# A first hand-synchronised pre-norm GNN layer: layer norm and batch norm, sorted-edge softmax aggregation by chunks, and a windowed MLP

A Trainium2 kernel in raw Bass, reviewed for correctness before it was run.

## The reference

~~~python
import numpy as np
import jax
import jax.numpy as jnp
def _softmax(x, axis=-1):
    return jax.nn.softmax(x, axis=axis)
def _gelu(x):
    return jax.nn.gelu(x, approximate=True)
def _silu(x):
    return jax.nn.silu(x)
def _sigmoid(x):
    return jax.nn.sigmoid(x)
def _layernorm(x, axis=-1, eps=1e-05):
    m = jnp.mean(x, axis=axis, keepdims=True)
    v = jnp.var(x, axis=axis, keepdims=True)
    return (x - m) / jnp.sqrt(v + eps)
def _scatter_add(tgt, idx, src, axis=0):
    return tgt.at[idx].add(src)
def _segment_sum(src, seg, n):
    return jax.ops.segment_sum(src, seg, n)
kernel_name = 'mk_gnn_preln_d1_gnn_r8_282afd'
def setup_inputs(seed: int=0):
    np.random.seed(seed)
    _w = jnp.asarray
    def _rec_inputs():
        import jax
        import jax.numpy as jnp
        _gk = jax.random.key(seed)
        x = -0.000202 + 1 * jax.random.normal(jax.random.fold_in(_gk, 1), (6250, 128), jnp.float32)
        _s = jax.random.randint(jax.random.fold_in(_gk, 2), (50000,), 0, 6250, jnp.int32)
        _d = jax.random.randint(jax.random.fold_in(_gk, 3), (50000,), 0, 6250, jnp.int32)
        _loop = jnp.arange(6250, dtype=jnp.int32)
        src = jnp.concatenate([_s, _d, _loop])
        dst = jnp.concatenate([_d, _s, _loop])
        _o = jnp.argsort(dst, stable=True)
        src = src[_o]
        dst = dst[_o]
        edge_attr_128 = -5.16925e-05 + 1.00005 * jax.random.normal(jax.random.fold_in(_gk, 11), (106250, 128), jnp.float32)
        return (x, src, dst, edge_attr_128)
    x, src, dst, edge_attr_128 = _rec_inputs()
    def _L0_gnn_setup():
        import jax, jax.numpy as jnp
        import numpy as np
        N, E, H = (6250, 100000, 128)
        EPS = 1e-07
        BN_EPS = 1e-05
        LN_EPS = 1e-05
        key = jax.random.key(seed)
        ks = jax.random.split(key, 12)
        return dict(h=jax.random.normal(ks[0], (N, H), jnp.float32), edge_index=jax.random.randint(ks[1], (2, E), 0, N, dtype=jnp.int32), edge_attr=jax.random.normal(ks[2], (E, H), jnp.float32), bn_weight=1.0 + 0.1 * jax.random.normal(ks[3], (H,), jnp.float32), bn_bias=0.1 * jax.random.normal(ks[4], (H,), jnp.float32), bn_mean=0.1 * jax.random.normal(ks[5], (H,), jnp.float32), bn_var=jax.random.uniform(ks[6], (H,), jnp.float32, 0.5, 1.5), t=jnp.array(1.0, jnp.float32), W1=jax.random.normal(ks[7], (H, 2 * H), jnp.float32) / np.float32(np.sqrt(H)), b1=jnp.zeros((2 * H,), jnp.float32), ln_weight=jnp.ones((2 * H,), jnp.float32), ln_bias=jnp.zeros((2 * H,), jnp.float32), W2=jax.random.normal(ks[8], (2 * H, H), jnp.float32) / np.float32(np.sqrt(2 * H)), b2=jnp.zeros((H,), jnp.float32))
    _L0_gnn_all = _L0_gnn_setup()
    _L0_gnn_in = {k: v for k, v in _L0_gnn_all.items() if k in ('bn_weight', 'bn_bias', 'bn_mean', 'bn_var', 't', 'W1', 'b1', 'ln_weight', 'ln_bias', 'W2', 'b2')}
    del _L0_gnn_all
    return {'x': x, 'src': src, 'dst': dst, 'edge_attr_128': edge_attr_128, 'L0_gnn_bn_weight': _L0_gnn_in['bn_weight'], 'L0_gnn_bn_bias': _L0_gnn_in['bn_bias'], 'L0_gnn_bn_mean': _L0_gnn_in['bn_mean'], 'L0_gnn_bn_var': _L0_gnn_in['bn_var'], 'L0_gnn_t': _L0_gnn_in['t'], 'L0_gnn_W1': _L0_gnn_in['W1'], 'L0_gnn_b1': _L0_gnn_in['b1'], 'L0_gnn_ln_weight': _L0_gnn_in['ln_weight'], 'L0_gnn_ln_bias': _L0_gnn_in['ln_bias'], 'L0_gnn_W2': _L0_gnn_in['W2'], 'L0_gnn_b2': _L0_gnn_in['b2']}
def reference(x, src, dst, edge_attr_128, L0_gnn_bn_weight, L0_gnn_bn_bias, L0_gnn_bn_mean, L0_gnn_bn_var, L0_gnn_t, L0_gnn_W1, L0_gnn_b1, L0_gnn_ln_weight, L0_gnn_ln_bias, L0_gnn_W2, L0_gnn_b2):
    import jax
    import jax.numpy as jnp
    def _L0_gnn_ref(h, edge_index, edge_attr, bn_weight, bn_bias, bn_mean, bn_var, t, W1, b1, ln_weight, ln_bias, W2, b2):
        import jax, jax.numpy as jnp
        import numpy as np
        N, E, H = (6250, 100000, 128)
        EPS = 1e-07
        BN_EPS = 1e-05
        LN_EPS = 1e-05
        x = h
        hn = (x - bn_mean) * jax.lax.rsqrt(bn_var + BN_EPS) * bn_weight + bn_bias
        hn = jax.nn.relu(hn)
        src, dst = (edge_index[0], edge_index[1])
        msg = jax.nn.relu(hn[src] + edge_attr) + EPS
        logits = msg * t
        seg_max = jax.ops.segment_max(jax.lax.stop_gradient(logits), dst, num_segments=N)
        seg_max = jnp.where(jnp.isfinite(seg_max), seg_max, 0.0)
        ex = jnp.exp(logits - seg_max[dst])
        denom = jax.ops.segment_sum(ex, dst, num_segments=N)
        alpha = ex / (denom[dst] + 1e-16)
        agg = jax.ops.segment_sum(msg * alpha, dst, num_segments=N)
        out = agg + hn
        y = out @ W1 + b1
        mu = y.mean(-1, keepdims=True)
        var = ((y - mu) ** 2).mean(-1, keepdims=True)
        y = (y - mu) * jax.lax.rsqrt(var + LN_EPS) * ln_weight + ln_bias
        y = jax.nn.relu(y)
        y = y @ W2 + b2
        return x + y
    edge_index = jnp.stack([src, dst])
    h = jnp.maximum(_layernorm(x, axis=-1), 0.0)
    x = x + _L0_gnn_ref(h, edge_index, edge_attr_128, L0_gnn_bn_weight, L0_gnn_bn_bias, L0_gnn_bn_mean, L0_gnn_bn_var, L0_gnn_t, L0_gnn_W1, L0_gnn_b1, L0_gnn_ln_weight, L0_gnn_ln_bias, L0_gnn_W2, L0_gnn_b2)
    return x
_drawn_inputs = setup_inputs
def setup_inputs(seed=0):
    import zlib
    import numpy as np
    out = dict(_drawn_inputs(seed))
    spreads = {'L0_gnn_b1': (0.0, 0.385),
     'L0_gnn_ln_weight': (1.0, 0.2),
     'L0_gnn_ln_bias': (0.0, 0.1),
     'L0_gnn_b2': (0.0, 0.1)}
    factors = {}
    for name, (base, spread) in spreads.items():
        noise = np.random.default_rng([zlib.crc32(name.encode()), seed]).standard_normal(out[name].shape)
        drawn = base * np.exp(spread * noise) if base else spread * noise
        out[name] = jnp.asarray(drawn.astype(out[name].dtype))
    for name, factor in factors.items():
        out[name] = (out[name] * factor).astype(out[name].dtype)
    return out
~~~

## The kernel

A first version; none has passed the check yet.

The kernel computes the whole layer in one program with explicit semaphores on five instruction streams. It normalises x into h and hn, then walks the dst-sorted edges in 64 chunks of 1664. Each chunk gathers hn rows onto edge_attr with an accumulating DMA, finds per-segment maxima with a forward and a backward min/max scan, and sums through one-hot matmuls into a 128-node window of an on-chip table. An exponential factor rescales the one segment that a chunk shares with its predecessor. A final loop over 49 node windows forms the aggregate, adds hn, runs the MLP and adds x + h.

~~~python
import concourse.bass as bass
from concourse import mybir
from contextlib import ExitStack
FP32 = mybir.dt.float32
BF16 = mybir.dt.bfloat16
I32 = mybir.dt.int32
ALU = mybir.AluOpType
ACT = mybir.ActivationFunctionType
AX = mybir.AxisListType
P = 128
N = 6250
E = 106250
H = 128
H2 = 2 * H
T = 13
CE = T * P
K = -(-E // CE)
EP = K * CE
SLOTS = 4
NB = 8
RB = EP // P // NB
NW = 6250 + P
BIG = 1.5e38
SMEPS = 1e-7
BNEPS = 1e-5
LNEPS = 1e-5
def build(nc, x, src, dst, ea, bn_w, bn_b, bn_m, bn_v, t_in, W1, b1, ln_w, ln_b, W2, b2, out):
    hn_dram = nc.dram_tensor("hn_rows", (N, H), FP32).ap()
    xh_dram = nc.dram_tensor("xh_rows", (N, H), FP32).ap()
    cap_dram = nc.dram_tensor("cap_row", (EP + 1,), BF16).ap()
    ctx = ExitStack()
    with ctx:
        def sb(name, shape, dt=FP32):
            return ctx.enter_context(nc.sbuf_tensor(name, shape, dt))
        def sem(name):
            return ctx.enter_context(nc.semaphore(name))
        ident = sb("ident", [P, P])
        iota = sb("iota", [P, P])
        ones_row = sb("ones_row", [1, P])
        ones_row16 = sb("ones_row16", [1, P], BF16)
        ones_col = sb("ones_col", [P, 1])
        bnp = sb("bnp", [P, 4, H])
        bnA = sb("bnA", [P, H])
        bnB = sb("bnB", [P, H])
        tcol = sb("tcol", [P, 1])
        w1s = sb("w1s", [P, H2])
        w2s = sb("w2s", [P, 2, H])
        b1s = sb("b1s", [1, H2])
        b2s = sb("b2s", [1, H])
        lncol = sb("lncol", [P, 2, 2])
        capw = sb("capw", [RB, NB, P], BF16)
        cap0w = sb("cap0w", [1, 1], BF16)
        srcT = sb("srcT", [P, K * T])
        dstT = sb("dstT", [P, K * T])
        dl = sb("dl", [P, K, T])
        nbf = sb("nbf", [P, K])
        nbi = sb("nbi", [1, K], I32)
        gidx = sb("gidx", [P, SLOTS, T], I32)
        S = sb("S", [P, SLOTS, T, H])
        capr = sb("capr", [1, SLOTS, CE + 1], BF16)
        cap = sb("cap", [P, 2, CE + 1], BF16)
        zT = sb("zT", [P, 2, CE])
        Mf = sb("Mf", [P, 2, CE])
        Mb = sb("Mb", [P, 2, CE])
        ex = sb("ex", [P, 2, T, H])
        OH = sb("OH", [P, 2, T, P])
        def early(t, a):
            return t[0:RB, :, :, :].rearrange("r a j c -> r (a j c)")[:, 0:a * NB * P]
        idx_i = early(ex, 3).bitcast(I32).rearrange("r (a b p) -> r a b p", a=3, b=NB)
        idx_f = early(OH, 3).rearrange("r (a b p) -> r a b p", a=3, b=NB)
        cmp_f = early(ex, 1).rearrange("r (b p) -> r b p", b=NB)
        carry = sb("carry", [P, SLOTS, 2])
        fac = sb("fac", [P, SLOTS])
        tab = sb("tab", [P, 2, NW])
        xw = sb("xw", [P, H])
        hw = sb("hw", [P, H])
        oT = sb("oT", [P, 4, P])
        st = sb("st", [P, 6])
        xst = sb("xst", [P, 13, 6])
        xmv = sb("xmv", [P, 4, 13, 2])
        xrs = sb("xrs", [P, 4, 13])
        xnm = sb("xnm", [P, 4, 13])
        mv = sb("mv", [P, 8])
        yn = sb("yn", [P, H2])
        h2 = sb("h2", [P, 2, P])
        res = sb("res", [P, H])
        def pb(name):
            return ctx.enter_context(nc.psum_tensor(name, [P, 512], FP32))
        ping = [pb("ping0"), pb("ping1")]
        MT = ctx.enter_context(nc.psum_tensor("MT", [P, 2048], FP32))
        DN = pb("DN")
        PM = pb("PM")
        s_turn_sp = sem("sync_waited")
        s_turn_gp = sem("gpsimd_waited")
        s_turn_dve = sem("vector_waited")
        s_idx = sem("idx_rows_loaded")
        s_bn = sem("bn_loaded")
        s_x = [sem(f"x_piece_loaded{q}") for q in range(4)]
        s_xvar = sem("x_variance_ready")
        s_xsd = sem("x_std_ready")
        s_xsc = sem("x_scale_ready")
        s_h = sem("h_piece_ready")
        s_xh = sem("x_plus_h_ready")
        s_xhp = [sem(f"x_plus_h_stored{q}") for q in range(4)]
        s_par = sem("mlp_params_loaded")
        s_hnw = sem("hn_rows_stored")
        s_capw = sem("cap_row_stored")
        s_const = sem("constants_ready")
        s_dve = sem("dve_steps")
        s_act = sem("act_steps")
        s_std = sem("bn_std_ready")
        s_ab = sem("bn_affine_ready")
        s_abT = sem("bn_affine_transposed")
        s_abc = sem("bn_columns_ready")
        s_aff = sem("hn_affine_done")
        s_hn = sem("hn_piece_ready")
        s_hnp = sem("hn_stored")
        s_if = sem("idx_float_ready")
        s_capc = sem("cap_rows_ready")
        s_iT = sem("idx_transposed")
        s_iTc = sem("idx_transposes_copied")
        s_nbp = sem("window_bases_broadcast")
        s_nb = sem("window_bases_ready")
        s_ea = [sem(f"edge_attr_loaded{q}") for q in range(SLOTS)]
        s_tail = sem("edge_attr_tail_loaded")
        s_capr = [sem(f"cap_loaded{q}") for q in range(SLOTS)]
        s_gi = sem("gather_idx_ready")
        s_g = [sem(f"gathered{q}") for q in range(SLOTS)]
        s_relu = sem("relu_done")
        s_unit = sem("psum_unit_ready")
        s_evac = sem("psum_unit_evacuated")
        s_fwd = sem("forward_max_done")
        s_scan = sem("scans_done")
        s_cm = sem("carry_min_done")
        s_gap = sem("carry_gap_ready")
        s_mT = sem("max_transposed")
        s_d = sem("logit_gap_ready")
        s_fac = sem("carry_factor_ready")
        s_exp = sem("exp_done")
        s_p = sem("weighted_msg_ready")
        s_sum = sem("sums_ready")
        s_mrg = sem("chunk_merged")
        s_tab0 = sem("tables_cleared")
        s_xw = sem("x_window_loaded")
        s_xT = sem("x_window_transposed")
        s_hT = sem("hn_window_ready")
        s_o = sem("mlp_input_ready")
        s_y = sem("hidden_ready")
        s_var = sem("ln_stats_ready")
        s_sd = sem("ln_std_ready")
        s_nrm = sem("ln_scale_ready")
        s_yn = sem("hidden_normalised")
        s_yT = sem("hidden_transposed")
        s_h2 = sem("hidden_activated")
        s_o2 = sem("mlp_output_ready")
        s_res = sem("result_ready")
        s_out = sem("result_stored")
        XQ, XJ = 4, 12
        XT = N - XQ * XJ * P
        tiles = [XJ, XJ, XJ, XJ + 1]
        xq = [S[:, q, 0:tiles[q], :] for q in range(XQ)]
        hbuf = (Mf[:, 0, :], Mf[:, 1, :], Mb[:, 0, :], Mb[:, 1, :])
        hq = [hbuf[q][:, 0:tiles[q] * H].rearrange("p (j c) -> p j c", c=H) for q in range(XQ)]
        def piece(rows, q):
            return rows[0:XQ * XJ * P, :].rearrange("(p q j) c -> q p j c", p=P, q=XQ)[q]
        WT = -(-N // P)
        def window(m):
            return m * P if not isinstance(m, int) or m < WT - 1 else N - P
        block = ctx.enter_context(nc.Block())
        @block.sync
        def _(sp):
            FULL = (NB - 1) * RB * P
            last_rows = (E - FULL) // P
            sp.wait_ge(s_const, 1)
            for a, (arr, o) in enumerate(((src, 0), (dst, 0), (dst, 1))):
                sp.dma_start(idx_i[:, a, 0:NB - 1, :],
                             arr[o:o + FULL].rearrange("(b r p) -> r b p", b=NB - 1, r=RB)).then_inc(s_idx, 16)
                sp.dma_start(idx_i[0:last_rows, a, NB - 1, :],
                             arr[FULL + o:FULL + o + last_rows * P].rearrange("(r p) -> r p", p=P)).then_inc(s_idx, 16)
                rest = E - FULL - last_rows * P - o
                sp.dma_start(idx_i[last_rows:last_rows + 1, a, NB - 1, 0:rest],
                             arr[E - rest:E].rearrange("(a n) -> a n", a=1)).then_inc(s_idx, 16)
            for q in range(XQ):
                sp.dma_start(xq[q][:, 0:XJ, :], piece(x, q)).then_inc(s_x[q], 16)
            sp.dma_start(xq[XQ - 1][0:XT, XJ, :], x[N - XT:N, :]).then_inc(s_x[XQ - 1], 16)
            sp.dma_start(xq[XQ - 1][XT:P, XJ, :], x[0:P - XT, :]).then_inc(s_x[XQ - 1], 16)
            for i, v in enumerate((bn_w, bn_b, bn_m, bn_v)):
                sp.dma_start(bnp[:, i, :], v.rearrange("(a n) -> a n", a=1).to_broadcast([P, H])).then_inc(s_bn, 16)
            for q in range(XQ):
                sp.wait_ge(s_xh, q + 1)
                sp.dma_start(piece(xh_dram, q), xq[q][:, 0:XJ, :]).then_inc(s_xhp[q], 16)
                if q == XQ - 1:
                    sp.dma_start(xh_dram[N - XT:N, :], xq[q][0:XT, XJ, :]).then_inc(s_xhp[q], 16)
                sp.wait_ge(s_hn, q + 1)
                sp.dma_start(piece(hn_dram, q), hq[q][:, 0:XJ, :]).then_inc(s_hnp, 16)
                if q == XQ - 1:
                    sp.dma_start(hn_dram[N - XT:N, :], hq[q][0:XT, XJ, :]).then_inc(s_hnp, 16)
            sp.wait_ge(s_capc, 1)
            for b in range(NB):
                sp.dma_start(cap_dram[1 + b * RB * P:1 + (b + 1) * RB * P].rearrange("(r p) -> r p", p=P),
                             capw[:, b, :]).then_inc(s_capw, 16)
            sp.dma_start(cap_dram[0:1].rearrange("(a n) -> a n", a=1), cap0w[:, :]).then_inc(s_capw, 16)
            with nc.allow_non_contiguous_dma(reason="small parameter columns"):
                sp.dma_start(tcol[:, :], t_in.rearrange("(a n) -> a n", a=1).to_broadcast([P, 1])).then_inc(s_par, 16)
                sp.dma_start(lncol[:, 0, :], ln_w.rearrange("(h c) -> c h", c=H)).then_inc(s_par, 16)
                sp.dma_start(lncol[:, 1, :], ln_b.rearrange("(h c) -> c h", c=H)).then_inc(s_par, 16)
            sp.dma_start(w1s[:, :], W1).then_inc(s_par, 16)
            sp.dma_start(w2s[:, :, :], W2.rearrange("(h p) n -> p h n", p=P)).then_inc(s_par, 16)
            sp.dma_start(b1s[:, :], b1.rearrange("(a n) -> a n", a=1)).then_inc(s_par, 16)
            sp.dma_start(b2s[:, :], b2.rearrange("(a n) -> a n", a=1)).then_inc(s_par, 16)
            sp.wait_ge(s_capw, 16 * (NB + 1))
            def load(k, slot, first):
                if first:
                    sp.wait_ge(s_xhp[slot], 16 if slot < XQ - 1 else 32)
                else:
                    sp.wait_ge(s_sum, k - SLOTS + 1)
                    sp.sem_inc(s_turn_sp, 1)
                if isinstance(k, int) and k == K - 1:
                    full = (E - k * CE) // P
                    rest = E - k * CE - full * P
                    sp.dma_start(S[:, slot, 0:full, :],
                                 ea[k * CE:k * CE + full * P, :].rearrange("(j p) c -> p j c", p=P)).then_inc(s_tail, 16)
                    sp.dma_start(S[0:rest, slot, full, :], ea[E - rest:E, :]).then_inc(s_tail, 16)
                    sp.dma_start(S[rest:P, slot, full, :], ea[0:P - rest, :]).then_inc(s_tail, 16)
                    for j in range(full + 1, T):
                        sp.dma_start(S[:, slot, j, :], ea[0:P, :]).then_inc(s_tail, 16)
                else:
                    sp.dma_start(S[:, slot, :, :],
                                 ea[bass.ds(k * CE, CE), :].rearrange("(j p) c -> p j c", p=P)).then_inc(s_ea[slot], 16)
                sp.dma_start(capr[0:1, slot, :],
                             cap_dram[bass.ds(k * CE, CE + 1)].rearrange("(a n) -> a n", a=1)).then_inc(s_capr[slot], 16)
            for k in range(SLOTS):
                load(k, k, True)
            with sp.Fori(1, K // SLOTS - 1) as i:
                for u in range(SLOTS):
                    load(i * SLOTS + u, u, False)
            for k in range(K - SLOTS, K):
                load(k, k % SLOTS, False)
            def mlp(m):
                wb = window(m)
                if not isinstance(m, int) or m > 0:
                    sp.wait_ge(s_res, m)
                    sp.sem_inc(s_turn_sp, 1)
                sp.dma_start(xw[:, :], xh_dram[bass.ds(wb, P), :]).then_inc(s_xw, 16)
                sp.dma_start(hw[:, :], hn_dram[bass.ds(wb, P), :]).then_inc(s_xw, 16)
                sp.wait_ge(s_res, m + 1)
                sp.sem_inc(s_turn_sp, 1)
                sp.dma_start(out[bass.ds(wb, P), :], res[:, :]).then_inc(s_out, 16)
                sp.wait_ge(s_out, (m + 1) * 16)
                sp.sem_inc(s_turn_sp, 1)
            for m in range(1):
                mlp(m)
            with sp.Fori(1, WT - 1) as m:
                mlp(m)
            mlp(WT - 1)
        @block.gpsimd
        def _(gp):
            gp.memset(idx_i[:, 0, NB - 1, :], 0)
            gp.memset(idx_i[:, 1:3, NB - 1, :], N).then_inc(s_const, 1)
            gp.memset(ident[:, :], 0.0).then_inc(s_const, 1)
            gp.wait_ge(s_const, 2)
            gp.affine_select(out=ident[:, :], in_=ident[:, :], compare_op=ALU.not_equal, fill=1.0, base=0,
                             pattern=[[-1, P]], channel_multiplier=1).then_inc(s_const, 1)
            gp.iota(iota[:, :], [[1, P]], base=0, channel_multiplier=0,
                    allow_small_or_imprecise_dtypes=True).then_inc(s_const, 1)
            gp.memset(ones_row[:, :], 1.0)
            gp.memset(ones_row16[:, :], 1.0)
            gp.memset(cap0w[:, :], -BIG)
            gp.memset(ones_col[:, :], 1.0).then_inc(s_const, 1)
            gp.memset(tab[:, :, :], 0.0).then_inc(s_tab0, 1)
            for q in range(XQ):
                gp.wait_ge(s_h, q + 1)
                gp.tensor_tensor(xq[q], xq[q], hq[q], ALU.add).then_inc(s_xh, 1)
            gp.wait_ge(s_hnp, 16 * (XQ + 1))
            def gather(k, slot):
                gp.wait_ge(s_gi, k + 1)
                if isinstance(k, int) and k == K - 1:
                    gp.wait_ge(s_tail, 16 * (3 + T - 1 - (E - k * CE) // P))
                else:
                    gp.wait_ge(s_ea[slot], (k // SLOTS + 1) * 16 if isinstance(k, int) else (k - slot) * (16 // SLOTS) + 16)
                gp.sem_inc(s_turn_gp, 1)
                for j in range(T):
                    gp.indirect_dma_start(S[:, slot, j, :], None, hn_dram[:, :],
                                          bass.IndirectOffsetOnAxis(ap=gidx[:, slot, j:j + 1], axis=0),
                                          compute_op=ALU.add).then_inc(s_g[slot], 16)
            for k in range(SLOTS):
                gather(k, k)
            with gp.Fori(1, K // SLOTS - 1) as i:
                for u in range(SLOTS):
                    gather(i * SLOTS + u, u)
            for k in range(K - SLOTS, K):
                gather(k, k % SLOTS)
        @block.scalar
        def _(act):
            act.wait_ge(s_std, 1)
            act.activation(bnp[:, 3, :], bnp[:, 3, :], ACT.Sqrt).then_inc(s_std, 1)
            def normalise(q):
                act.wait_ge(s_xvar, q + 1)
                act.activation(xrs[:, q, :], xmv[:, q, :, 1], ACT.Sqrt).then_inc(s_xsd, 1)
                act.wait_ge(s_xsc, q + 1)
                for j in range(tiles[q]):
                    ins = act.activation(hq[q][:, j, :], xq[q][:, j, :], ACT.Relu,
                                         bias=xnm[:, q, j:j + 1], scale=xrs[:, q, j:j + 1])
                ins.then_inc(s_h, 1)
            def relu_hn(q):
                act.wait_ge(s_aff, q + 1)
                act.activation(hq[q], hq[q], ACT.Relu).then_inc(s_hn, 1)
            normalise(0)
            for q in range(1, XQ):
                normalise(q)
                relu_hn(q - 1)
            relu_hn(XQ - 1)
            act.wait_ge(s_iTc, 2)
            for k in range(SLOTS):
                act.activation(gidx[:, k, :], srcT[:, k * T:(k + 1) * T], ACT.Copy).then_inc(s_gi, 1)
            act.wait_ge(s_par, 16 * 7)
            def stage1(k, slot, par, early):
                def runs(v):
                    return (v // SLOTS) if isinstance(v, int) else None
                rounds = (k // SLOTS + 1) * T * 16 if isinstance(k, int) else (k - slot) * (T * 16 // SLOTS) + T * 16
                act.wait_ge(s_g[slot], rounds)
                act.activation(S[:, slot, :, :], S[:, slot, :, :], ACT.Relu).then_inc(s_relu, 1)
                if not (isinstance(k, int) and k >= K - SLOTS):
                    act.activation(gidx[:, slot, :], srcT[:, bass.ds((k + SLOTS) * T, T)], ACT.Copy).then_inc(s_gi, 1)
                if not early:
                    act.wait_ge(s_scan, k - 1)
                    act.wait_ge(s_gap, k - 1)
                for u in range(8):
                    g = u // 2
                    n = min(512, CE + 1 - 512 * g) if u % 2 == 0 else min(512, CE - 512 * g)
                    act.wait_ge(s_unit, k * 8 + u + 1)
                    if u % 2 == 0:
                        act.activation(cap[:, par, 512 * g:512 * g + n], ping[0][:, 0:n], ACT.Copy).then_inc(s_evac, 1)
                    else:
                        act.activation(zT[:, par, 512 * g:512 * g + n], ping[1][:, 0:n], ACT.Copy,
                                       scale=tcol[:, 0:1]).then_inc(s_evac, 1)
            def stage2(k, slot, par):
                act.wait_ge(s_gap, k + 1)
                act.activation(fac[:, slot:slot + 1], carry[:, slot, 1:2], ACT.Exp).then_inc(s_fac, 1)
                act.wait_ge(s_d, k + 1)
                act.activation(ex[:, par, :, :], ex[:, par, :, :], ACT.Exp).then_inc(s_exp, 1)
            for k in range(SLOTS):
                stage1(k, k, k % 2, k < 2)
                if k:
                    stage2(k - 1, k - 1, (k - 1) % 2)
            with act.Fori(1, K // SLOTS - 1) as i:
                for u in range(SLOTS):
                    stage1(i * SLOTS + u, u, u % 2, False)
                    stage2(i * SLOTS + u - 1, (u - 1) % SLOTS, (u - 1) % 2)
            for k in range(K - SLOTS, K):
                stage1(k, k % SLOTS, k % 2, False)
                stage2(k - 1, (k - 1) % SLOTS, (k - 1) % 2)
            stage2(K - 1, (K - 1) % SLOTS, (K - 1) % 2)
            def mlp(m):
                act.wait_ge(s_var, m + 1)
                act.activation(mv[:, 3:4], mv[:, 2:3], ACT.Sqrt).then_inc(s_sd, 1)
                act.wait_ge(s_nrm, m + 1)
                act.activation(yn[:, :], PM[:, 0:H2], ACT.Identity, bias=mv[:, 5:6], scale=mv[:, 4:5]).then_inc(s_yn, 1)
                act.wait_ge(s_yT, m + 1)
                act.activation(h2[:, 0, :], PM[:, 256:384], ACT.Relu, bias=lncol[:, 1, 0:1], scale=lncol[:, 0, 0:1])
                act.activation(h2[:, 1, :], PM[:, 384:512], ACT.Relu, bias=lncol[:, 1, 1:2], scale=lncol[:, 0, 1:2]).then_inc(s_h2, 1)
            mlp(0)
            with act.Fori(1, WT - 1) as m:
                mlp(m)
            mlp(WT - 1)
        @block.vector
        def _(v):
            count = [0]
            def link(ins):
                count[0] += 1
                ins.then_inc(s_dve, 1)
                v.wait_ge(s_dve, count[0])
            v.wait_ge(s_bn, 64)
            link(v.tensor_scalar(bnp[:, 3, :], bnp[:, 3, :], BNEPS, None, ALU.add))
            v.tensor_copy(bnA[:, 0:1], bnp[:, 3, 0:1]).then_inc(s_std, 1)
            v.wait_ge(s_std, 2)
            link(v.reciprocal(bnp[:, 3, :], bnp[:, 3, :]))
            link(v.tensor_tensor(bnA[:, :], bnp[:, 3, :], bnp[:, 0, :], ALU.mult))
            link(v.tensor_tensor(bnB[:, :], bnp[:, 2, :], bnA[:, :], ALU.mult))
            v.tensor_tensor(bnB[:, :], bnp[:, 1, :], bnB[:, :], ALU.subtract).then_inc(s_ab, 1)
            v.wait_ge(s_ab, 1)
            v.wait_ge(s_idx, 16 * 9)
            v.tensor_copy(idx_f[:, :, :, :], idx_i[:, :, :, :]).then_inc(s_if, 1)
            def stats(q):
                v.wait_ge(s_x[q], 16 if q < XQ - 1 else 48)
                for j in range(tiles[q]):
                    ins = v.bn_stats(xst[:, j, :], xq[q][:, j, :])
                link(ins)
                for j in range(tiles[q]):
                    ins = v.bn_aggr(xmv[:, q, j, :], xst[:, j, :])
                link(ins)
                if tiles[q] < 13:
                    link(v.memset(xmv[:, q, 12, :], 1.0))
                v.tensor_scalar(xmv[:, q, :, 1], xmv[:, q, :, 1], LNEPS, None, ALU.add).then_inc(s_xvar, 1)
                v.wait_ge(s_xsd, q + 1)
                link(v.reciprocal(xrs[:, q, :], xrs[:, q, :]))
                v.scalar_tensor_tensor(xnm[:, q, :], xmv[:, q, :, 0], -1.0, xrs[:, q, :], ALU.mult, ALU.mult).then_inc(s_xsc, 1)
            def affine(q):
                v.wait_ge(s_xh, q + 1)
                bA = bnA[:, :].rearrange("p (a c) -> p a c", a=1).to_broadcast([P, tiles[q], H])
                bB = bnB[:, :].rearrange("p (a c) -> p a c", a=1).to_broadcast([P, tiles[q], H])
                link(v.tensor_tensor(hq[q], hq[q], bA, ALU.mult))
                v.tensor_tensor(hq[q], hq[q], bB, ALU.add).then_inc(s_aff, 1)
            stats(0)
            v.wait_ge(s_if, 1)
            link(v.tensor_tensor(cmp_f, idx_f[:, 2, :, :], idx_f[:, 1, :, :], ALU.is_equal))
            v.tensor_scalar(capw[:, :, :], cmp_f, 0.5, 2 * BIG, ALU.subtract, ALU.mult).then_inc(s_capc, 1)
            stats(1)
            affine(0)
            v.wait_ge(s_iT, 1)
            for a, column in enumerate((srcT, dstT)):
                for b in range(2):
                    o = 1024 * a + 512 * b
                    v.tensor_copy(column[:, b * 4 * RB:(b + 1) * 4 * RB], MT[:, o:o + 4 * RB]).then_inc(s_iTc, 1)
            stats(2)
            affine(1)
            v.wait_ge(s_nbp, 1)
            link(v.tensor_copy(nbf[:, :], PM[:, 0:K]))
            v.tensor_copy(nbi[:, :], nbf[0:1, :])
            v.tensor_tensor(dl[:, :, :], dstT[:, :].rearrange("p (k j) -> p k j", j=T),
                            nbf[:, :].rearrange("p (k a) -> p k a", a=1).to_broadcast([P, K, T]),
                            ALU.subtract).then_inc(s_nb, 1)
            stats(3)
            affine(2)
            affine(3)
            v.wait_ge(s_nb, 1)
            v.wait_ge(s_tab0, 1)
            v.wait_ge(s_par, 16 * 7)
            v.wait_ge(s_hnp, 16 * (XQ + 1))
            v.memset(carry[:, SLOTS - 1, 0:1], -BIG)
            link(v.memset(Mf[:, 1, CE - 1:CE], -BIG))
            def gap_onehot(k, slot, par, early):
                v.wait_ge(s_mT, k + 1)
                if not early:
                    v.wait_ge(s_sum, k - 1)
                v.scalar_tensor_tensor(ex[:, par, :, :].rearrange("p j c -> p (j c)"),
                                       S[:, slot, :, :].rearrange("p j c -> p (j c)"), tcol[:, 0:1],
                                       MT[:, 0:CE], ALU.mult, ALU.subtract).then_inc(s_d, 1)
                for j in range(T):
                    v.tensor_scalar(OH[:, par, j, :], iota[:, :], dl[:, k, j:j + 1] if isinstance(k, int) else dl[:, bass.ds(k, 1), j], None, ALU.is_equal)
            def scans(k, slot, par):
                v.wait_ge(s_evac, (k + 1) * 8)
                v.tensor_tensor_scan(Mf[:, par, :], cap[:, par, 0:CE], zT[:, par, :],
                                     Mf[:, 1 - par, CE - 1:CE], ALU.min, ALU.max).then_inc(s_fwd, 1)
                v.tensor_tensor(carry[:, slot, 0:1], Mf[:, 1 - par, CE - 1:CE], cap[:, par, 0:1], ALU.min).then_inc(s_cm, 1)
                v.wait_ge(s_fwd, k + 1)
                v.tensor_tensor_scan(Mb[:, par, ::-1], cap[:, par, 1:CE + 1][:, ::-1], Mf[:, par, ::-1],
                                     -BIG, ALU.min, ALU.max).then_inc(s_scan, 1)
                v.wait_ge(s_scan, k + 1)
                v.wait_ge(s_cm, k + 1)
                v.tensor_tensor(carry[:, slot, 1:2], carry[:, slot, 0:1], Mb[:, par, 0:1], ALU.subtract).then_inc(s_gap, 1)
            def merge(k, slot):
                v.wait_ge(s_sum, k + 1)
                v.wait_ge(s_fac, k + 1)
                nb = v.value_load(nbi[0:1, k:k + 1] if isinstance(k, int) else nbi[0:1, bass.ds(k, 1)], min_val=0, max_val=N)
                dn = DN[:, 0:256].rearrange("p (a n) -> p a n", a=2)
                if not isinstance(k, int) or k > 0:
                    v.wait_ge(s_mrg, k)
                v.scalar_tensor_tensor(tab[:, :, bass.ds(nb, 1)], tab[:, :, bass.ds(nb, 1)], fac[:, slot:slot + 1],
                                       dn[:, :, 0:1], ALU.mult, ALU.add)
                v.tensor_copy(tab[:, :, bass.ds(nb + 1, P - 1)], dn[:, :, 1:P]).then_inc(s_mrg, 1)
            def weight(k, slot, par):
                v.wait_ge(s_exp, k + 1)
                v.tensor_tensor(S[:, slot, :, :], S[:, slot, :, :], ex[:, par, :, :], ALU.mult).then_inc(s_p, 1)
            def step(k, u):
                peeled = isinstance(k, int)
                if not peeled or k >= 1:
                    gap_onehot(k - 1, (u - 1) % SLOTS, (u - 1) % 2, peeled and k - 1 < 2)
                if not peeled or k < K:
                    scans(k, u, u % 2)
                if not peeled or k >= 2:
                    merge(k - 2, (u - 2) % SLOTS)
                if not peeled or k >= 1:
                    weight(k - 1, (u - 1) % SLOTS, (u - 1) % 2)
            for k in range(SLOTS):
                step(k, k)
            with v.Fori(1, K // SLOTS - 1) as i:
                for u in range(SLOTS):
                    step(i * SLOTS + u, u)
            for k in range(K - SLOTS, K + 1):
                step(k, k % SLOTS)
            merge(K - 1, (K - 1) % SLOTS)
            v.wait_ge(s_mrg, K)
            L = [0]
            def mlp(m):
                wb = window(m)
                c = count[0]
                n = [0]
                def link2(ins):
                    n[0] += 1
                    ins.then_inc(s_act, 1)
                    v.wait_ge(s_act, m * 9 + n[0])
                D = tab[:, 0, bass.ds(wb, P)]
                Nn = tab[:, 1, bass.ds(wb, P)]
                link2(v.tensor_scalar(oT[:, 0, :], D, 1e-16, None, ALU.add))
                link2(v.reciprocal(oT[:, 1, :], oT[:, 0, :]))
                link2(v.scalar_tensor_tensor(oT[:, 2, :], D, SMEPS, Nn, ALU.mult, ALU.add))
                link2(v.tensor_tensor(oT[:, 2, :], oT[:, 2, :], oT[:, 1, :], ALU.mult))
                v.wait_ge(s_xT, m + 1)
                v.tensor_tensor(oT[:, 3, :], oT[:, 2, :], PM[:, 0:P], ALU.add).then_inc(s_o, 1)
                v.wait_ge(s_y, m + 1)
                link2(v.bn_stats(st[:, :], PM[:, 0:H2]))
                v.sem_inc(s_turn_dve, 1)
                link2(v.bn_aggr(mv[:, 0:2], st[:, :]))
                v.tensor_scalar(mv[:, 2:3], mv[:, 1:2], LNEPS, None, ALU.add).then_inc(s_var, 1)
                v.wait_ge(s_sd, m + 1)
                link2(v.reciprocal(mv[:, 4:5], mv[:, 3:4]))
                link2(v.tensor_tensor(mv[:, 6:7], mv[:, 0:1], mv[:, 4:5], ALU.mult))
                link2(v.tensor_scalar(mv[:, 5:6], mv[:, 6:7], -1.0, None, ALU.mult))
                v.tensor_copy(mv[:, 7:8], mv[:, 5:6]).then_inc(s_nrm, 1)
                v.wait_ge(s_o2, m + 1)
                if not isinstance(m, int) or m > 0:
                    v.wait_ge(s_out, m * 16)
                v.tensor_tensor(res[:, :], xw[:, :], PM[:, 0:H], ALU.add).then_inc(s_res, 1)
            mlp(0)
            with v.Fori(1, WT - 1) as m:
                mlp(m)
            mlp(WT - 1)
        @block.tensor
        def _(pe):
            pe.wait_ge(s_const, 5)
            pe.wait_ge(s_if, 1)
            for a in range(2):
                for b in range(NB):
                    o = 1024 * a + 512 * (b // 4) + RB * (b % 4)
                    ins = pe.transpose(MT[:, o:o + RB], idx_f[:, a, b, :], ident[0:RB, 0:RB])
            ins.then_inc(s_iT, 1)
            pe.wait_ge(s_iTc, 4)
            pe.matmul(PM[:, 0:K], ones_row[0:1, :], dstT[0:1, 0:K * T:T], start=True, stop=True).then_inc(s_nbp, 1)
            pe.wait_ge(s_nb, 1)
            def transposes(k, slot, par, early):
                rounds = (k // SLOTS + 1) * 16 if isinstance(k, int) else (k - slot) * (16 // SLOTS) + 16
                pe.wait_ge(s_capr[slot], rounds)
                for u in range(8):
                    g = u // 2
                    if not (early and u < 2):
                        pe.wait_ge(s_evac, k * 8 + u - 1)
                    if u % 2 == 0:
                        n = min(512, CE + 1 - 512 * g)
                        pe.matmul(ping[0][:, 0:n], ones_row16[0:1, :], capr[0:1, slot, 512 * g:512 * g + n],
                                  start=True, stop=True).then_inc(s_unit, 1)
                    else:
                        if u == 1:
                            pe.wait_ge(s_relu, k + 1)
                        for j in range(4 * g, min(4 * g + 4, T)):
                            ins = pe.transpose(ping[1][:, (j - 4 * g) * P:(j - 4 * g + 1) * P], S[:, slot, j, :], ident[:, :])
                        ins.then_inc(s_unit, 1)
            def max_transposes(k, par, early):
                pe.wait_ge(s_scan, k + 1)
                if not early:
                    pe.wait_ge(s_d, k)
                for j in range(T):
                    ins = pe.transpose(MT[:, j * P:(j + 1) * P], Mb[:, par, j * P:(j + 1) * P], ident[:, :])
                ins.then_inc(s_mT, 1)
            def sums(k, slot, par, early):
                pe.wait_ge(s_p, k + 1)
                if not early:
                    pe.wait_ge(s_mrg, k)
                for j in range(T):
                    pe.matmul(DN[:, 0:P], ex[:, par, j, :], OH[:, par, j, :], start=(j == 0), stop=(j == T - 1),
                              skip_group_check=True)
                    ins = pe.matmul(DN[:, P:2 * P], S[:, slot, j, :], OH[:, par, j, :], start=False, stop=(j == T - 1),
                                    skip_group_check=True)
                ins.then_inc(s_sum, 1)
            def step(k, u):
                peeled = isinstance(k, int)
                if not peeled or k < K:
                    transposes(k, u, u % 2, peeled and k == 0)
                    max_transposes(k, u % 2, peeled and k == 0)
                if not peeled or k >= 1:
                    sums(k - 1, (u - 1) % SLOTS, (u - 1) % 2, peeled and k == 1)
            for k in range(SLOTS):
                step(k, k)
            with pe.Fori(1, K // SLOTS - 1) as i:
                for u in range(SLOTS):
                    step(i * SLOTS + u, u)
            for k in range(K - SLOTS, K + 1):
                step(k, k % SLOTS)
            def mlp(m):
                pe.wait_ge(s_xw, (m + 1) * 32)
                if not isinstance(m, int) or m > 0:
                    pe.wait_ge(s_res, m)
                pe.transpose(PM[:, 0:P], hw[:, :], ident[:, :]).then_inc(s_xT, 1)
                pe.wait_ge(s_o, m + 1)
                pe.matmul(PM[:, 0:H2], oT[:, 3, :], w1s[:, :], start=True, stop=False)
                pe.matmul(PM[:, 0:H2], ones_row[0:1, :], b1s[0:1, :], start=False, stop=True).then_inc(s_y, 1)
                pe.wait_ge(s_yn, m + 1)
                pe.transpose(PM[:, 256:384], yn[:, 0:H], ident[:, :])
                pe.transpose(PM[:, 384:512], yn[:, H:H2], ident[:, :]).then_inc(s_yT, 1)
                pe.wait_ge(s_h2, m + 1)
                pe.matmul(PM[:, 0:H], h2[:, 0, :], w2s[:, 0, :], start=True, stop=False)
                pe.matmul(PM[:, 0:H], h2[:, 1, :], w2s[:, 1, :], start=False, stop=False)
                pe.matmul(PM[:, 0:H], ones_row[0:1, :], b2s[0:1, :], start=False, stop=True).then_inc(s_o2, 1)
            mlp(0)
            with pe.Fori(1, WT - 1) as m:
                mlp(m)
            mlp(WT - 1)
_INS = ['x', 'src', 'dst', 'edge_attr_128', 'L0_gnn_bn_weight', 'L0_gnn_bn_bias', 'L0_gnn_bn_mean', 'L0_gnn_bn_var',
        'L0_gnn_t', 'L0_gnn_W1', 'L0_gnn_b1', 'L0_gnn_ln_weight', 'L0_gnn_ln_bias', 'L0_gnn_W2', 'L0_gnn_b2']
def kernel(**inputs):
    import numpy as np
    import concourse.bacc as bacc
    from concourse.bass_utils import run_bass_kernel_spmd
    nc = bacc.Bacc("TRN2", target_bir_lowering=False, num_devices=1)
    arrays, args = {}, []
    for name in _INS:
        a = np.ascontiguousarray(inputs[name])
        arrays[f"in_{name}"] = a
        args.append(nc.dram_tensor(f"in_{name}", a.shape, mybir.dt.from_np(a.dtype), kind="ExternalInput").ap())
    args.append(nc.dram_tensor("out_rows", (N, H), FP32, kind="ExternalOutput").ap())
    build(nc, *args)
    r = run_bass_kernel_spmd(nc, [arrays], core_ids=[0])
    return r.results[0]["out_rows"]
~~~

## The check

The check is the build for the chip, then a run in the instruction-level simulator with its race detector on. The run must end, and the outputs must be finite and agree with the reference within bounds. The ways it can end:

A. it passes
B. a data race: two accesses to the same memory (SBUF, PSUM or DRAM) that nothing orders, a PSUM bank conflict among them
C. a semaphore race: a wait that different increments can meet, or an increment or clear that is not ordered with a wait and can change what the wait sees
D. deadlock or hang: instructions wait on each other for ever, whether the build finds the cycle, the simulator stops, or the run times out
E. NaN or inf turns up in an output or on the way
F. wrong values: finite, but they differ from the reference by more than the check allows
G. a read of memory that was never written or still holds another tile's data, or an access out of bounds
H. the build refuses the kernel: no space, an operand or instruction that the hardware rules do not allow, or a check of the builder such as low-precision accumulation
I. the chip stops the program with an error

## The review, before the run

**Space.** The SBUF tensors sum to about 192,300 bytes per partition, of which `tab` takes 51,024. PSUM is exactly eight banks: two `ping`, four in `MT`, then `DN` and `PM`. About 80 semaphores are used.

**Slots of S and capr.** `sp.wait_ge(s_sum, k - SLOTS + 1)` means chunk k-4 has been summed. That follows its relu, transposes, gap and weighting, so the reload is ordered. The first four loads wait on `s_xhp[slot]`, 16 or 32, which matches one or two stores. Gathers wait for the full load count. The tail chunk has full=11, rest=10 and four DMAs, and the wait is 16*(3+13-1-11)=64. `s_g` is waited only at complete rounds of 208. `gidx` is rewritten only after that wait.

**Double buffers.**
- `cap` and `zT`: ACT waits `s_scan` and `s_gap` at k-1, so all readers of chunk k-2 are done.
- `Mb`: `gap_onehot(k-1)` waits `s_mT` at k before `scans(k)` overwrites the half used by k-2.
- `ex` and `OH`: `v.wait_ge(s_sum, k - 1)` covers `sums(k-2)`.
- `fac` and `carry`: four slots; DVE order and `s_fac` close both directions.

**PSUM.** Ping unit U=8k+u waits `s_evac` at U-1, which is the evacuation of U-2. `MT` is guarded by `s_d`, `DN` by `s_mrg`, and `PM` by the chain `s_o`, `s_yn`, `s_h2`, `s_res`. In `sums` the second group uses `start=False`. The Trainium skill's "PSUM — Partial Sum Buffer" says a first-flag matmul clears the written bits of the whole bank in the quadrants it writes. The j=0 matmul into columns 128–255 therefore overwrites, and later ones add.

**Aliases.** `idx_i` and `cmp_f` live in `ex`, and `idx_f` in `OH`. `s_if`, `s_iT` and DVE's later `link` waits retire them long before chunk 0. The h pieces live in `Mf` and `Mb`; DVE waits `s_hnp` at 80, five stores, before its memset there. `xmv[:, q, 12, :]` is set to 1.0 where a piece has only 12 tiles, so no unwritten byte is read.

**Same-engine dependencies.** The Trainium skill's "VectorE: DVE Perf Modes" warns that the pipeline drain does not protect a read after write. Each DVE chain goes through `link`, `link2` or a named semaphore. `link2` runs nine times per window, matching `m * 9 + n[0]`. The scans wait `s_fwd`, `s_scan` and `s_cm`.

**Deadlock.** PE step k needs `scans(k)` and `gap_onehot(k-1)`. DVE step k needs PE step k-1 and ACT `stage1(k)`, then `stage2(k-1)`. No cycle appears. The set-up interleaving of `stats`, `affine`, `normalise` and `relu_hn` also resolves.

**Loop ends.** The loop covers k=4..59 and the peeled code 60..63, plus the drain step 64. The MLP covers 0, 1..47 and 48. The last window starts at 6122 and overlaps rows of the previous one, but SP waits `s_out` between the two stores.

**Numerics.** `2 * BIG` is 3e38, finite in fp32. A segment break gives a gap near -1.5e38 and a factor of 0. A continuing segment is rescaled by exp(M_old - M_new). The mean in-degree is 17, so 128 nodes hold about 2176 edges, far above 1664, and the window is safe. Padding goes to node 6250, a column that is never read back. The largest table access ends at 6378, which equals `NW`. The 1e-7 enters as `D*SMEPS + Nn`, as the reference requires.

**Least trusted.** The loop form of `gap_onehot` passes `dl[:, bass.ds(k, 1), j]` as a pointer scalar at a register-held offset. `merge` uses a runtime `nb` in two table views, and the backward scan uses reversed slices. Indices and bounds are right, so what remains is whether the builder accepts these forms. The `sem_inc` calls after register-valued waits before DMAs and before `bn_aggr` suggest that encoding limits were considered.

Chances: A 64%, B 8%, C 3%, D 4%, E 2%, F 5%, G 2%, H 11%, I 1%.

Forecast: A

## The result

The version passed the check.

## Why

One passing run is the only evidence. It shows that the version builds, ends, raises no race and agrees with the reference. Which line is needed for what is read from the code, and each slip named below is not run.

**Carried maximum.** `cap` holds +1.5e38 where an edge continues its predecessor's segment and -1.5e38 where it does not. The forward scan forms max(min(cap, state), z), so a break drops the old state. The backward scan uses `cap[:, par, 1:CE + 1][:, ::-1]`, so each element asks whether its successor belongs to it. Using `cap[:, par, 0:CE]` there would join the wrong neighbours. `carry[:, slot, 0:1]` takes the previous chunk's last maximum through `cap[:, par, 0:1]`. The factor is therefore exp(M_old - M_new) on a continued segment and exp of about -1.5e38, which is 0, on a break.

**Table merge.** Only the first column of a window can hold an earlier chunk's sum, and only it is scaled by `fac`. `v.tensor_copy(tab[:, :, bass.ds(nb + 1, P - 1)], dn[:, :, 1:P])` overwrites the rest. That is right because dst is sorted. `v.wait_ge(s_mrg, k)` orders the overlapping windows of successive merges.

**Two groups in DN.** The first matmul of a chunk has `start=(j == 0)` and clears the written bits of the bank. The first one into columns 128 to 255 has `start=False`, finds the bits clear and overwrites. With `start=(j == 0)` there as well, it would clear the bits of columns 0 to 127 after their first partial sum. The j=1 matmul would then overwrite that sum and lose tile 0's denominator.

**Edge slots.** A slot is reloaded after `sp.wait_ge(s_sum, k - SLOTS + 1)`, when chunk k-4 has passed its last reader. Raising the allowance by one would let the load overlap the sums of chunk k-4. The thirteen accumulating gathers share one semaphore per slot, but ACT waits only for complete rounds of 208, and the next round's indices are written after that wait. Partial counts are never used.

**Shared memory.** `idx_i` and `cmp_f` lie in `ex`, `idx_f` in `OH`, and the hn pieces in `Mf` and `Mb`. `v.wait_ge(s_hnp, 16 * (XQ + 1))` asks for 80, which is four stores plus the remainder. A count of 64 would not show that all five have landed. The memset of `Mf` at column 1663 itself touches no hn piece, since the piece there ends at column 1535. The first instruction to overwrite a stored piece is the forward scan of chunk 0, which also follows chunk 0's gathers and so GpSimd's own wait for 80.

**A transitive order.** In the last loop SP reads `hn_dram` without waiting on `s_hnp` itself. It has waited on `s_sum`, whose matmuls follow gathers that GpSimd issued only after `gp.wait_ge(s_hnp, 16 * (XQ + 1))`. For `xh_dram`, SP waited on all four `s_xhp` semaphores in its first four loads.

**Forms the builder had to accept.** The register-held `dl[:, bass.ds(k, 1), j]`, the table views at a runtime `nb` and the reversed scan slices all built.

**Not settled.** Nothing shows how close the result is to the bound. The 128-node window rests on the drawn degrees (mean 17, so about 98 nodes per chunk) and no line checks it. Whether the `s_turn_*` increments are needed is also open, as no engine waits on them.

## On a chip

The check above ends in a simulator, so nothing shown gives the chip's values or timing. The Trainium skill's "ScalarE: Activation LUTs" measures `exp` off by up to 165 units in the last place and calls the `sqrt` budget loose; the kernel uses both, and how much of the error bound that takes is not shown.

## The review in hindsight

The forecast was right. What decided it was counting rather than trusting names: 64 for the tail's four loads, 80 for the five hn stores, nine `link2` steps against `m * 9 + n[0]`, ping evacuations two units back, and the bit-clearing argument for `DN`. The deadlock paragraph placed the steps of PE, DVE and ACT against each other, without SP and GpSimd, and found no cycle.

Three points were thin. Of the heart of the numerics, the scan recurrence was covered only by its effect and the overwrite of columns 1 to 127 in `merge` not at all; the min/max forms and the sorted dst would have closed them by reading. The MLP loop's read of `hn_dram`, which SP does not guard directly, was not mentioned, though it is ordered through `s_sum`. The remark that the `sem_inc` calls "suggest that encoding limits were considered" rests on nothing printed.

The place it trusted least, the register-held operands, was a question of builder acceptance that the printed code could not answer. The pass answers it.

## What to carry to other kernels

When two matmul groups are open at once in the same PSUM bank and 32-partition quadrants, follow the written bits matmul by matmul: of their matmuls, only the first one issued there may carry the start flag, and the groups must use disjoint columns. When several DMAs share a semaphore, check that every wait asks for a complete round and that the next round cannot begin before that round has landed. For a buffer reused under another name, and for DRAM scratch read by an engine that never waits on its store, write out the chain of waits from last access to next access.
